# A change to a kernel

A Trainium2 kernel in raw Bass. Each change is traced through the code before it is run; then its result is given, and at the end why.

## The inputs

From the reference program:

~~~python
kernel_name = 'mk_decoder_postln_d1_seqx_r4_9c2466'
~~~

The reference program's inputs, by name, type and shape:

~~~text
x: float32 [4, 512, 512]
ctx_1024: float32 [4, 512, 256]
L0_attn_Wq: float32 [512, 512]
L0_attn_bq: float32 [512]
L0_attn_Wk: float32 [512, 512]
L0_attn_bk: float32 [512]
L0_attn_Wv: float32 [512, 512]
L0_attn_bv: float32 [512]
L0_attn_Wo: float32 [512, 512]
L0_attn_bo: float32 [512]
L0_xattn_Wq: float32 [128, 256]
L0_xattn_bq: float32 [128]
L0_xattn_Wk: float32 [128, 256]
L0_xattn_bk: float32 [128]
L0_ffn_w_gate: float32 [2048, 512]
L0_ffn_w_up: float32 [2048, 512]
L0_ffn_w_down: float32 [512, 2048]
~~~

## The kernel

This version passes the check below. Parts that the changes do not touch are left out, as marked.

~~~python
from contextlib import ExitStack
import numpy as np
import concourse.bass as bass
from concourse import mybir
F32 = mybir.dt.float32
F32R = mybir.dt.float32r
ALU = mybir.AluOpType
ACT = mybir.ActivationFunctionType
AX = mybir.AxisListType
P = 128
B, S, E = 4, 512, 512
H, D = 16, 32
CTX, DK = 256, 128
HID = 2048
ST = S // P
KT = E // P
CT = CTX // P
G = H // 4
TILES = 16
PROBS = 4
SLOTS = G * TILES
HT = HID // P
EPS = 1e-5
MASKED = -1e30
LAG = 3
ROW = (3, 2, 0, 1)
SWAP = [i ^ 1 for i in range(32)]
FIRST = TILES + 3
PLAN = {("r", 0): 21, ("v", 2): 22, ("t", 2): 27, ("q", 3): 27, ("k", 3): 31, ("v", 3): 35, ("r", 1): 39,
        ("t", 3): 41, ("q", 4): 47, ("k", 4): 51, ("r", 2): 55, ("v", 4): 56, ("t", 4): 61, ("q", 5): 61,
        ("k", 5): 65, ("r", 3): 69, ("v", 5): 70, ("t", 5): 75, ("q", 6): 75, ("k", 6): 79}
SPLIT_X = (39, 40, 41, 42)
OUTPUT = {73: 0, 75: 1, 77: 2, 79: 3}
def plan(turn):
    if turn == "first":
        return {(kind, g - G): t - SLOTS for (kind, g), t in PLAN.items() if t >= SLOTS and kind != "r"}
    return {(kind, g): t for (kind, g), t in PLAN.items() if turn == "loop" or g < G}
def halves(turn, later):
    keys = [(("q", 1), PLAN["q", G + 1] - SLOTS)] + list(plan("first").items()) + list(plan("loop").items())
    keys = [((kind, g), t + later) for (kind, g), t in keys if kind in "qk" and (turn != "last" or g < G)]
    return [(key, t) for key, t in keys if t in span(turn)]
def span(turn):
    return range(FIRST) if turn == "first" else range(FIRST, FIRST + SLOTS)
class Count:
    def __init__(self, sem, per, base=0):
        self.sem, self.per, self.base = sem, per, base
    def at(self, b, k):
        return b * self.per + (self.base + k)
def passed(eng, b, count):
    if not isinstance(b, int):
        eng.sem_inc(count.sem, 1)
def attention_phase(nc, ctx, d, x1_dram):
    def sb(name, shape, dt=F32):
        return ctx.enter_context(nc.sbuf_tensor(name, shape, dt))
    def sem(name, per=0, base=0):
        return Count(ctx.enter_context(nc.semaphore(name)), per, base)
    w_hi = sb("w_hi", [P, 3 * G, KT, P], F32R)
    w_lo = sb("w_lo", [P, 3 * G, KT, P], F32R)
    wo_hi = sb("wo_hi", [P, KT, E], F32R)
    wo_lo = sb("wo_lo", [P, KT, E], F32R)
    x_raw = sb("x_raw", [P, KT, S])
    xT_hi = sb("xT_hi", [P, KT, S], F32R)
    xT_lo = sb("xT_lo", [P, KT, S], F32R)
    res = sb("res", [P, ST, E])
    qs = sb("qs", [P, 2, 4, S], F32R)
    ks = sb("ks", [P, 2, 4, S], F32R)
    raw = sb("raw", [P, 2, S])
    swp = sb("swp", [P, S])
    rot = sb("rot", [P, S])
    qk_hi = sb("qk_hi", [P, 2, S], F32R)
    qk_lo = sb("qk_lo", [P, 2, S], F32R)
    vT = sb("vT", [P, S])
    vg = sb("vg", [P, 2, ST, P])
    prob = sb("prob", [P, PROBS, S])
    pT = sb("pT", [P, 4, 10 * P])
    nmax = sb("nmax", [P, 2, TILES])
    rsum = sb("rsum", [P, 2, ST, 4])
    rrec = sb("rrec", [P, TILES])
    rb = sb("rb", [P, ST, 4, D])
    o = sb("heads", [P, S])
    oT_hi = sb("oT_hi", [P, G, S], F32R)
    oT_lo = sb("oT_lo", [P, G, S], F32R)
    cos = sb("cos", [P, S])
    sin = sb("sin", [P, S])
    mask = sb("mask", [P, S])
    ident = sb("ident", [P, P])
    bcol = sb("bcol", [P, 3 * G])
    bo = sb("bo", [P, E])
    stats = sb("stats", [P, ST, 6])
    mv = sb("mv", [P, ST, 2])
    rstd = sb("rstd", [P, ST])
    veps = sb("veps", [P, ST])
    mhalf = sb("mhalf", [P, 1])
    def w_stage(c):
        if c < G - 1:
            return pT[:].rearrange("p h n -> p (h n)")[:, 3 * KT * P * c:3 * KT * P * (c + 1)]
        return res[:].rearrange("p s e -> p (s e)")[:, 0:3 * KT * P if c < G else KT * E]
    pj = ctx.enter_context(nc.psum_tensor("pj", [P, 2, S], F32))
    ps = ctx.enter_context(nc.psum_tensor("ps", [P, 2, S], F32))
    pa = ctx.enter_context(nc.psum_tensor("pa", [P, S], F32))
    pb = ctx.enter_context(nc.psum_tensor("pb", [P, S], F32))
    pc = ctx.enter_context(nc.psum_tensor("pc", [P, S], F32))
    pv = ctx.enter_context(nc.psum_tensor("pv", [P, S], F32))
    scratch = nc.dram_tensor("qk_scratch", (4 * P, S), F32, kind="Internal").ap()
    WEIGHTED = [(0, 0, 1, 6), (0, 1, 1, 8), (1, 1, 1, 9), (0, 2, 2, 0), (1, 2, 2, 2), (2, 2, 2, 4), (3, 3, 1, 7)]
    const_in = sem("const_in")
    sp_passed, dve_passed, pool_passed = (sem(f"{n}_passed") for n in ("sp", "dve", "pool"))
    w_in = [sem(f"w_in{c}") for c in range(G + 1)]
    w_hi_done, w_lo_done = sem("w_hi_done"), sem("w_lo_done")
    x_in = sem("x_in", 16, 16)
    xhi_done = sem("xhi_done", KT, KT)
    xlo_done = sem("xlo_done", KT, KT)
    pj_full = sem("pj_full", len(PLAN), 10)
    pj_moved = sem("pj_moved", len(PLAN), 10)
    swap_done = sem("swap_done", 2 * G, 2)
    sin_done = sem("sin_done", 2 * G, 2)
    cos_done = sem("cos_done", 2 * G, 2)
    rot_done = sem("rot_done", 2 * G, 2)
    qkhi_done = sem("qkhi_done", 2 * G, 2)
    qklo_done = sem("qklo_done", 2 * G, 2)
    stored = sem("stored", 64 * G, 64)
    stacked = sem("stacked", 128 * G, 128)
    s_done = sem("s_done", SLOTS)
    max_done = sem("max_done", SLOTS)
    exp_done = sem("exp_done", SLOTS)
    t_done = sem("t_done", SLOTS)
    a_moved, b_moved, c_moved = (sem(f"{n}_moved", H) for n in "abc")
    rec_done = sem("rec_done", G)
    rb_done = sem("rb_done", G)
    av_done = sem("av_done", G)
    o_done = sem("o_done", G)
    ohi_done, olo_done = sem("ohi_done", G), sem("olo_done", G)
    wo_done = sem("wo_done", ST)
    res_in = sem("res_in", 16)
    res_done = sem("res_done", ST)
    z_done = sem("z_done", ST)
    stats_done = sem("stats_done", ST)
    mv_done = sem("mv_done", ST)
    rstd_done = sem("rstd_done", ST)
    veps_done = sem("veps_done", ST)
    x1_done = sem("x1_done", ST)
    x1_stored = sem("x1_stored", 16, 16)
    half_done = sem("half_done")
    before = [("q", 0), ("k", 0), ("v", 0), ("t", 0), ("q", 1)] + list(plan("first"))
    USES = {turn: {key: n for n, key in enumerate(plan(turn))} | {key: n - len(before) for n, key in enumerate(before)}
            for turn in ("loop", "last")}
    USES["first"] = USES["loop"]
    def wait_moved(eng, b, turn, kind, g):
        eng.wait_ge(pj_moved.sem, pj_moved.at(b, USES[turn][kind, g] + 1))
    block = ctx.enter_context(nc.Block())
    @block.sync
    def _(sp):
        sp.dma_start(x_raw[:], d["xT"][0:P, :]).then_inc(x_in.sem, 16)
        sp.dma_start(w_stage(0), d["w_qkv"][0:P, :]).then_inc(w_in[0].sem, 16)
        for dst, name in ((bcol, "bcol"), (cos, "cos"), (sin, "sin"), (ident, "ident"), (mask, "mask")):
# ... lines 156 to 162 left out
        def stack(b, g):
            for u in range(2):
                m = 2 * (g - 1) + u
                rows = 2 * u * P
                if g and not u:
                    sp.wait_ge(stacked.sem, stacked.at(b, 128 * (g - 1)))
                    passed(sp, b, sp_passed)
# ... lines 170 to 183 left out
        def turn(b, kind):
            stack(b, 2)
            if kind == "loop":
                sp.wait_ge(xhi_done.sem, xhi_done.at(b, 0))
                passed(sp, b, sp_passed)
                sp.wait_ge(xlo_done.sem, xlo_done.at(b, 0))
                passed(sp, b, sp_passed)
                sp.dma_start(x_raw[:], d["xT"][bass.ts(b + 1, P), :]).then_inc(x_in.sem, 16)
            sp.wait_ge(x1_stored.sem, x1_stored.at(b, 0))
            passed(sp, b, sp_passed)
            sp.dma_start(res[:], d["x"][bass.ts(b, P), :]).then_inc(res_in.sem, 16)
            for g in range(3, G + 2 if kind == "loop" else G):
                stack(b, g)
            sp.wait_ge(x1_done.sem, x1_done.at(b, ST))
# ... lines 198 to 204 left out
        with sp.Fori(0, B - 1) as b:
            turn(b, "loop")
        turn(B - 1, "last")
        sp.wait_ge(x1_stored.sem, x1_stored.at(B - 1, 16))
    @block.tensor
    def _(pe):
        def open_pj(b, turn, key):
            n = USES[turn][key]
            if n >= 2 - len(before):
                pe.wait_ge(pj_moved.sem, pj_moved.at(b, n - 1))
            return n % 2
        def close(mm, count):
            mm.then_inc(count.sem, 1)
        def projection(b, turn, kind, g, k):
            if k == 0:
                open_pj(b, turn, (kind, g))
                if kind == "q" and g in (0, G):
                    pe.wait_ge(xhi_done.sem, xhi_done.at(b, 0 if g < G else KT))
                    pe.wait_ge(xlo_done.sem, xlo_done.at(b, 0 if g < G else KT))
            bank = USES[turn][kind, g] % 2
            tile = 3 * (g % G) + "qkv".index(kind)
            for part, (w, x) in enumerate(((w_hi, xT_hi), (w_lo, xT_hi), (w_hi, xT_lo))):
                mm = pe.matmul(pj[:, bank, :], w[:, tile, k, :], x[:, k, :],
                               start=(part == 0 and k == 0), stop=(part == 2 and k == KT - 1))
            if k == KT - 1:
                close(mm, pj_full)
        def values(b, turn, g):
            bank = open_pj(b, turn, ("t", g))
            wait_moved(pe, b, turn, "v", g)
            for s in range(ST):
                mm = pe.transpose(pj[:, bank, s * P:(s + 1) * P], vT[:, s * P:(s + 1) * P], ident[:])
            close(mm, pj_full)
        def recips(b, turn, g):
            bank = open_pj(b, turn, ("r", g))
            pe.wait_ge(rb_done.sem, rb_done.at(b, g + 1))
            for s in range(ST):
                mm = pe.transpose(pj[:, bank, s * P:(s + 1) * P], rb[:, s, :, :].rearrange("p r d -> p (r d)"), ident[:])
            close(mm, pj_full)
        def scores(b, t):
            g, r, s = t // TILES, t % TILES // ST, ROW[t % ST]
            if t % TILES == 0:
                pe.wait_ge(stacked.sem, stacked.at(b, 128 * g))
            if t >= 2:
                pe.wait_ge(max_done.sem, max_done.at(b, t - 1))
            w = max(2, s + 1) * P
            close(pe.matmul(ps[:, t % 2, 0:w], qs[:, g % 2, r, s * P:(s + 1) * P], ks[:, g % 2, r, 0:w],
                            start=True, stop=True), s_done)
        def transposes(b, t):
            h, s = t // ST, ROW[t % ST]
            pe.wait_ge(exp_done.sem, exp_done.at(b, t + 1))
            if h and s:
                moved = (c_moved, b_moved, a_moved)[s - 1]
                pe.wait_ge(moved.sem, moved.at(b, h))
            for k in range(s + 1):
                dst = (pb, pc, pb, pa)[s]
                c = (k if s else 3) * P
                mm = pe.transpose(dst[:, c:c + P], prob[:, t % PROBS, k * P:(k + 1) * P], ident[:])
            close(mm, t_done)
        def weighted(b, turn, g):
            for moved in (a_moved, b_moved, c_moved):
                pe.wait_ge(moved.sem, moved.at(b, 4 * g + 4))
            wait_moved(pe, b, turn, "t", g)
            if g:
                pe.wait_ge(o_done.sem, o_done.at(b, g))
            for k, s, n, at in WEIGHTED:
                for r in range(4):
                    mm = pe.matmul(pv[D * r:D * r + D, s * P:(s + n) * P], vg[:, g % 2, k, D * r:D * r + D],
                                   pT[:, r, at * P:(at + n) * P], start=(k == 0), stop=(k == s + n - 1),
                                   tile_position=(0, D * r))
            close(mm, av_done)
        def output(b, s, part):
# ... lines 276 to 283 left out
            for k in range(KT // 2 * part, KT // 2 * (part + 1)):
                for p, (w, x) in enumerate(((wo_hi, oT_hi), (wo_lo, oT_hi), (wo_hi, oT_lo))):
                    mm = pe.matmul(pv[:], x[:, k, s * P:(s + 1) * P], w[:, k, :],
                                   start=(p == 0 and k == 0), stop=(p == 2 and k == KT - 1))
            if part:
                close(mm, wo_done)
        def slots(b, turn):
            end = SLOTS if turn == "last" else FIRST + SLOTS
            for t in span(turn):
                if t < end:
                    scores(b, t)
                for (kind, g), first in plan(turn).items():
                    if kind in "qkv" and first <= t < first + 4:
                        projection(b, turn, kind, g, t - first)
                    elif kind == "t" and t == first:
                        values(b, turn, g)
                    elif kind == "r" and t == first:
                        recips(b, turn, g)
                if LAG <= t < end + LAG:
                    transposes(b, t - LAG)
                if turn != "first" and t % TILES == 3 and t // TILES <= G:
                    weighted(b, turn, t // TILES - 1)
                if turn != "first":
                    for part in range(2):
                        if t - part in OUTPUT:
                            output(b, OUTPUT[t - part], part)
        def load_wait(c):
            pe.wait_ge(w_hi_done.sem, c)
            pe.wait_ge(w_lo_done.sem, c)
        load_wait(1)
        for kind in "qkv":
            for k in range(KT):
                projection(0, "first", kind, 0, k)
        pe.wait_ge(const_in.sem, 16 * 6)
        values(0, "first", 0)
        load_wait(2)
        for k in range(KT):
            projection(0, "first", "q", 1, k)
        load_wait(G)
        slots(0, "first")
        with pe.Fori(0, B - 1) as b:
            slots(b, "loop")
        slots(B - 1, "last")
    @block.scalar
    def _(act):
        def w_half(c):
            act.wait_ge(w_in[c].sem, 16)
            dst = w_hi[:, 3 * c:3 * c + 3, :, :] if c < G else wo_hi[:]
            flat = "p a k m -> p (a k m)" if c < G else "p k m -> p (k m)"
            act.copy(dst.rearrange(flat), w_stage(c)).then_inc(w_hi_done.sem, 1)
        def x_half(b, k, first=False):
            if not first and k == 0:
                n = USES["loop"]["v", G - 1]
                act.wait_ge(pj_full.sem, pj_full.at(b, n + 1))
                act.wait_ge(x_in.sem, x_in.at(b, 16))
            act.copy(xT_hi[:, k, :], x_raw[:, k, :]).then_inc(xhi_done.sem, 1)
        def from_pj(b, turn, kind, g):
            n = USES[turn][kind, g]
            act.wait_ge(pj_full.sem, pj_full.at(b, n + 1))
            src = pj[:, n % 2, :]
            if kind in "qk":
                u = "qk".index(kind)
                m = 2 * (g - 1) + u
                if g:
                    act.wait_ge(swap_done.sem, swap_done.at(b, m - 1))
                    act.wait_ge(cos_done.sem, cos_done.at(b, m - 1))
                ins = act.activation(raw[:, u, :], src, ACT.Identity, bias=bcol[:, 3 * (g % G) + u:3 * (g % G) + u + 1])
            elif kind == "v":
                ins = act.activation(vT[:], src, ACT.Identity, bias=bcol[:, 3 * (g % G) + 2:3 * (g % G) + 3])
            elif kind == "t":
                if g >= 2:
                    act.wait_ge(av_done.sem, av_done.at(b, g - 1))
                ins = act.copy(vg[:, g % 2, :, :].rearrange("p s m -> p (s m)"), src)
            else:
                if g:
                    act.wait_ge(olo_done.sem, olo_done.at(b, g))
                ins = act.copy(o[:], src)
            ins.then_inc(pj_moved.sem, 1)
        def qk_half(b, u, g):
            m = 2 * (g - 1) + u
            act.wait_ge(rot_done.sem, rot_done.at(b, m + 1))
            if g:
                act.wait_ge(stored.sem, stored.at(b, 64 * (g - 1)))
            act.copy(qk_hi[:, u, :], rot[:]).then_inc(qkhi_done.sem, 1)
        def exp(b, t):
            g, i, s = t // TILES, t % TILES, ROW[t % ST]
            w = (s + 1) * P
            act.wait_ge(max_done.sem, max_done.at(b, t + 1))
            act.activation(prob[:, t % PROBS, 0:w], prob[:, t % PROBS, 0:w], ACT.Exp, bias=nmax[:, g % 2, i:i + 1], scale=-1.0,
                           accum_out=rsum[:, g % 2, s, i // ST:i // ST + 1]).then_inc(exp_done.sem, 1)
        def move_a(b, h):
            if h >= 4:
                act.wait_ge(av_done.sem, av_done.at(b, h // 4))
            act.wait_ge(t_done.sem, t_done.at(b, ST * h + 1))
            act.copy(pT[:, h % 4, 0:8 * P].rearrange("p (k u m) -> p u k m", u=2, m=P)[:, 1, :, :],
                     pa[:].rearrange("p (k m) -> p k m", m=P)).then_inc(a_moved.sem, 1)
        def o_half(b, g):
            act.wait_ge(o_done.sem, o_done.at(b, g + 1))
            act.copy(oT_hi[:, g, :], o[:]).then_inc(ohi_done.sem, 1)
        def slots(b, turn):
            end = SLOTS if turn == "last" else FIRST + SLOTS
            for t in span(turn):
                if t < end:
                    exp(b, t)
                if t % ST == 0 and ST <= t < end + ST:
                    move_a(b, t // ST - 1)
                for (kind, g), first in plan(turn).items():
                    if t == first + (3 if kind in "qkv" else 0):
                        from_pj(b, turn, kind, g)
                for (kind, g), first in halves(turn, 6):
                    if t == first:
                        qk_half(b, "qk".index(kind), g)
                for g in range(G):
                    if turn != "first" and t == PLAN["r", g] + 2:
                        o_half(b, g)
                if turn == "loop" and t in SPLIT_X:
                    x_half(b, SPLIT_X.index(t))
        act.wait_ge(x_in.sem, 16)
        for k in range(KT):
            x_half(0, k, True)
        w_half(0)
        act.wait_ge(const_in.sem, 16 * 6)
        for u in range(2):
            from_pj(0, "first", "qk"[u], 0)
        w_half(1)
        qk_half(0, 0, 0)
        from_pj(0, "first", "v", 0)
        qk_half(0, 1, 0)
        from_pj(0, "first", "t", 0)
        from_pj(0, "first", "q", 1)
        for c in range(2, G + 1):
            w_half(c)
        slots(0, "first")
        with act.Fori(0, B - 1) as b:
            slots(b, "loop")
        slots(B - 1, "last")
    @block.vector
    def _(dve):
        def w_half(c):
            dve.wait_ge(w_hi_done.sem, c + 1)
            hi, lo = (w_hi[:, 3 * c:3 * c + 3, :, :], w_lo[:, 3 * c:3 * c + 3, :, :]) if c < G else (wo_hi[:], wo_lo[:])
            flat = "p a k m -> p (a k m)" if c < G else "p k m -> p (k m)"
            dve.tensor_tensor(lo.rearrange(flat), w_stage(c), hi.rearrange(flat).bitcast(F32),
                              ALU.subtract).then_inc(w_lo_done.sem, 1)
        def rotate(b, turn, u, g):
            m = 2 * (g - 1) + u
            wait_moved(dve, b, turn, "qk"[u], g)
            if g or u:
                dve.wait_ge(rot_done.sem, rot_done.at(b, m))
            passed(dve, b, dve_passed)
            dve.stream_shuffle(swp[:], raw[:, u, :], SWAP).then_inc(swap_done.sem, 1)
            dve.wait_ge(swap_done.sem, swap_done.at(b, m + 1))
            dve.tensor_tensor(swp[:], swp[:], sin[:], ALU.mult).then_inc(sin_done.sem, 1)
        def row_max(b, t):
            g, i, s = t // TILES, t % TILES, ROW[t % ST]
            w = (s + 1) * P
            dve.wait_ge(s_done.sem, s_done.at(b, t + 1))
            if t >= PROBS:
                dve.wait_ge(t_done.sem, t_done.at(b, t + 1 - PROBS))
            passed(dve, b, dve_passed)
            dve.tensor_tensor_reduce(prob[:, t % PROBS, 0:w], ps[:, t % 2, 0:w], mask[:, S - w:S], -D ** -0.5, 3e38,
                                     ALU.add, ALU.min, accum_out=nmax[:, g % 2, i:i + 1]).then_inc(max_done.sem, 1)
        def move_b(b, h):
            if h >= 4:
                dve.wait_ge(av_done.sem, av_done.at(b, h // 4))
            dve.wait_ge(t_done.sem, t_done.at(b, ST * h + 3))
            dve.tensor_copy(pT[:, h % 4, 0:8 * P].rearrange("p (k u m) -> p u k m", u=2, m=P)[:, 0, :, :],
                            pb[:].rearrange("p (k m) -> p k m", m=P)).then_inc(b_moved.sem, 1)
        def move_c(b, h):
            dve.wait_ge(t_done.sem, t_done.at(b, ST * h + 4))
            dve.tensor_copy(pT[:, h % 4, 8 * P:10 * P], pc[:, 0:2 * P]).then_inc(c_moved.sem, 1)
        def recips(b, g):
            dve.wait_ge(exp_done.sem, exp_done.at(b, TILES * (g + 1)))
            dve.reciprocal(rrec[:], rsum[:, g % 2, :, :].rearrange("p s r -> p (s r)")).then_inc(rec_done.sem, 1)
            dve.wait_ge(rec_done.sem, rec_done.at(b, g + 1))
            dve.tensor_copy(rb[:], rrec[:].rearrange("p (s r) -> p s r", r=4).unsqueeze(3)
                            .to_broadcast([P, ST, 4, D])).then_inc(rb_done.sem, 1)
        def normalize(b, turn, g):
            dve.wait_ge(av_done.sem, av_done.at(b, g + 1))
            wait_moved(dve, b, turn, "r", g)
            dve.tensor_tensor(o[:], pv[:], o[:], ALU.mult).then_inc(o_done.sem, 1)
        def summed(b, s):
            if s == 0:
                dve.wait_ge(res_done.sem, res_done.at(b, ST))
            dve.wait_ge(wo_done.sem, wo_done.at(b, s + 1))
            dve.tensor_tensor(res[:, s, :], pv[:], res[:, s, :], ALU.add).then_inc(z_done.sem, 1)
        def moments(b, s):
            dve.wait_ge(z_done.sem, z_done.at(b, s + 1))
            dve.bn_stats(stats[:, s, :], res[:, s, :]).then_inc(stats_done.sem, 1)
            dve.wait_ge(stats_done.sem, stats_done.at(b, s + 1))
            passed(dve, b, dve_passed)
            dve.bn_aggr(mv[:, s, :], stats[:, s, :]).then_inc(mv_done.sem, 1)
        def layer_norm(b, s):
            dve.wait_ge(rstd_done.sem, rstd_done.at(b, s + 1))
            dve.tensor_scalar(res[:, s, :], res[:, s, :], mv[:, s, 0:1], rstd[:, s:s + 1],
                              ALU.subtract, ALU.mult).then_inc(x1_done.sem, 1)
        def slots(b, turn):
            end = SLOTS if turn == "last" else FIRST + SLOTS
            for t in span(turn):
                if t < end:
                    row_max(b, t)
                if t % ST == 1 and ST <= t < end + ST:
                    move_b(b, t // ST - 1)
                if t % ST == 2 and ST <= t < end + ST:
                    move_c(b, t // ST - 1)
                if turn != "first" and t % TILES == 3 and t // TILES <= G:
                    recips(b, t // TILES - 1)
                for (kind, g), first in halves(turn, 4):
                    if t == first:
                        rotate(b, turn, "qk".index(kind), g)
                if turn == "first":
                    continue
                for g in range(G):
                    if t == PLAN["r", g] + 1:
                        normalize(b, turn, g)
                if t - 1 in OUTPUT:
                    summed(b, OUTPUT[t - 1])
                if t - 2 in OUTPUT:
                    moments(b, OUTPUT[t - 2])
                if t - 4 in OUTPUT:
                    layer_norm(b, OUTPUT[t - 4])
            if turn != "first":
                layer_norm(b, ST - 1)
        w_half(0)
        dve.wait_ge(const_in.sem, 16 * 6)
        rotate(0, "first", 0, 0)
        rotate(0, "first", 1, 0)
        for c in range(1, G + 1):
            w_half(c)
        slots(0, "first")
        with dve.Fori(0, B - 1) as b:
            slots(b, "loop")
        slots(B - 1, "last")
    @block.gpsimd
    def _(pool):
        def x_half(b, k, first=False):
            pool.wait_ge(xhi_done.sem, k + 1 if first else xhi_done.at(b, k + 1))
            pool.tensor_tensor(xT_lo[:, k, :], x_raw[:, k, :], xT_hi[:, k, :].bitcast(F32),
                               ALU.subtract).then_inc(xlo_done.sem, 1)
        def rotate(b, turn, u, g):
            m = 2 * (g - 1) + u
            wait_moved(pool, b, turn, "qk"[u], g)
            if g or u:
                pool.wait_ge(qklo_done.sem, qklo_done.at(b, m))
            pool.tensor_tensor(rot[:], raw[:, u, :], cos[:], ALU.mult).then_inc(cos_done.sem, 1)
            pool.wait_ge(cos_done.sem, cos_done.at(b, m + 1))
            pool.wait_ge(sin_done.sem, sin_done.at(b, m + 1))
            pool.tensor_tensor(rot[:], rot[:], swp[:], ALU.add).then_inc(rot_done.sem, 1)
            pool.wait_ge(qkhi_done.sem, qkhi_done.at(b, m + 1))
            pool.tensor_tensor(qk_lo[:, u, :], rot[:], qk_hi[:, u, :].bitcast(F32),
                               ALU.subtract).then_inc(qklo_done.sem, 1)
        def o_half(b, g):
            pool.wait_ge(ohi_done.sem, ohi_done.at(b, g + 1))
            pool.tensor_tensor(oT_lo[:, g, :], o[:], oT_hi[:, g, :].bitcast(F32),
                               ALU.subtract).then_inc(olo_done.sem, 1)
        def residual(b):
            pool.wait_ge(res_in.sem, res_in.at(b, 16))
            for s in range(ST):
                pool.tensor_tensor(res[:, s, :], res[:, s, :], bo[:], ALU.add).then_inc(res_done.sem, 1)
        def root(b, s):
            pool.wait_ge(mv_done.sem, mv_done.at(b, s + 1))
            passed(pool, b, pool_passed)
            pool.tensor_scalar(veps[:, s:s + 1], mv[:, s, 1:2], EPS, None, ALU.add).then_inc(veps_done.sem, 1)
            pool.wait_ge(veps_done.sem, veps_done.at(b, s + 1))
            pool.tensor_tensor(rstd[:, s:s + 1], veps[:, s:s + 1], mhalf[:], ALU.pow).then_inc(rstd_done.sem, 1)
        def slots(b, turn):
            for t in span(turn):
                for (kind, g), first in halves(turn, 4):
                    if t == first:
                        rotate(b, turn, "qk".index(kind), g)
                if turn == "first":
                    continue
                for g in range(G):
                    if t == PLAN["r", g] + 2:
                        o_half(b, g)
                if turn == "loop" and t in SPLIT_X:
                    x_half(b, SPLIT_X.index(t))
                if t == PLAN["q", G]:
                    residual(b)
                if t - 2 in OUTPUT:
                    root(b, OUTPUT[t - 2])
        pool.memset(mhalf[:], -0.5).then_inc(half_done.sem, 1)
        for k in range(KT):
            x_half(0, k, True)
        pool.wait_ge(const_in.sem, 16 * 6)
        rotate(0, "first", 0, 0)
        rotate(0, "first", 1, 0)
        pool.wait_ge(half_done.sem, 1)
        slots(0, "first")
        with pool.Fori(0, B - 1) as b:
            slots(b, "loop")
        slots(B - 1, "last")
NR = 4
BESIDE = {0: [("ctx", 0)], 1: [("qk", 0)], 2: [("e", 0), ("e", 1)], 3: [("e", 2), ("e", 3)],
          4: [("a", 0), ("a", 1)], 5: [("a", 2), ("a", 3)], 6: [("t", 0), ("t", 1)], 7: [("t", 2), ("t", 3)],
          8: [("m", 0)], 9: [("m", 1)], 10: [("m", 2)], 11: [("m", 3)]}
def feed_forward_phase(nc, ctx, d, x1_dram, out):
    def sb(name, shape, dt=F32):
        return ctx.enter_context(nc.sbuf_tensor(name, shape, dt))
    def sem(name, per=0, base=0):
        return Count(ctx.enter_context(nc.semaphore(name)), per, base)
    f_raw = sb("f_raw", [P, NR, 2 * KT * P + E])
    gu_hi = sb("gu_hi", [P, 2, 2, KT, P], F32R)
    gu_lo = sb("gu_lo", [P, 2, 2, KT, P], F32R)
    dn_hi = sb("dn_hi", [P, 2, E], F32R)
    dn_lo = sb("dn_lo", [P, 2, E], F32R)
    c_raw = sb("c_raw", [P, CT, S])
    c_hi = sb("c_hi", [P, CT, S], F32R)
    c_lo = sb("c_lo", [P, CT, S], F32R)
    p_raw = sb("p_raw", [P, 2, CT, DK])
    p_hi = sb("p_hi", [P, 2, CT, DK], F32R)
    p_lo = sb("p_lo", [P, 2, CT, DK], F32R)
    pbias = sb("pbias", [P, 2])
    qk = sb("cqk", [P, 2, S])
    qk_hi = sb("cqk_hi", [P, 2, S], F32R)
    qk_lo = sb("cqk_lo", [P, 2, S], F32R)
    e = sb("e", [P, KT, S])
    att_hi = sb("att_hi", [P, KT, S], F32R)
    att_lo = sb("att_lo", [P, KT, S], F32R)
    emax = sb("emax", [P, KT])
    nemax = sb("nemax", [P, KT])
    esum = sb("esum", [P, KT])
    erec = sb("erec", [P, KT])
    x = sb("x12", [P, ST, E])
    x1T_hi = sb("x1T_hi", [P, KT, S], F32R)
    x1T_lo = sb("x1T_lo", [P, KT, S], F32R)
    x2T_hi = sb("x2T_hi", [P, KT, S], F32R)
    x2T_lo = sb("x2T_lo", [P, KT, S], F32R)
    fin = sb("fin", [P, ST, E])
    th = sb("th", [P, S])
    half = sb("half", [P, S])
    gated = sb("gated", [P, S])
    g_hi = sb("g_hi", [P, 2, S], F32R)
    g_lo = sb("g_lo", [P, 2, S], F32R)
    ident = sb("ident2", [P, P])
    mhalf = sb("mhalf2", [P, 1])
    one = sb("one", [P, 1])
    stats, mv, veps, rstd = ([sb(f"{n}{k}", [P, ST, w]) for k in (2, 3)]
                             for n, w in (("stats", 6), ("mv", 2), ("veps", 1), ("rstd", 1)))
    pg = ctx.enter_context(nc.psum_tensor("pg", [P, S], F32))
    pu = ctx.enter_context(nc.psum_tensor("pu", [P, S], F32))
    pd = ctx.enter_context(nc.psum_tensor("pd", [P, ST, E], F32))
    px = ctx.enter_context(nc.psum_tensor("px", [P, 2, S], F32))
    const_in = sem("const2_in")
    sp_passed, dve_passed, pool_passed = (sem(f"{n}_passed2") for n in ("sp", "dve", "pool"))
    p_hi_done, p_lo_done = sem("p_hi_done"), sem("p_lo_done")
    half_done = sem("half2_done")
    x1_in = sem("x1_in", 16, 16)
    c_in = sem("c_in", 16, 16)
    chi_done, clo_done = sem("chi_done", 1, 1), sem("clo_done", 1, 1)
    qk_full, qk_moved = sem("cqk_full", 2, 2), sem("cqk_moved", 2, 2)
    qkhi_done, qklo_done = sem("cqkhi_done", 2, 2), sem("cqklo_done", 2, 2)
    e_full = sem("e_full", KT, KT)
    emax_done, nemax_done = sem("emax_done", KT, KT), sem("nemax_done", KT, KT)
    e_done = sem("e_done", KT, KT)
    erec_done, att_done = sem("erec_done", KT, KT), sem("att_done", KT, KT)
    a_full = sem("a_full", KT, KT)
    ahi_done, alo_done = sem("ahi_done", KT, KT), sem("alo_done", KT, KT)
    t1_full, t1hi_done, t1lo_done = (sem(n, ST, ST) for n in ("t1_full", "t1hi_done", "t1lo_done"))
    t2_full, t2hi_done, t2lo_done = (sem(n, ST, ST) for n in ("t2_full", "t2hi_done", "t2lo_done"))
    m_full = sem("m_full", ST, ST)
    raw_in = [sem(f"raw_in{n}", 16 * HT // NR) for n in range(NR)]
    guhi_done, gulo_done = sem("guhi_done", HT), sem("gulo_done", HT)
    dnhi_done, dnlo_done = sem("dnhi_done", HT), sem("dnlo_done", HT)
    g_full, u_full, d_full = sem("g_full", HT), sem("u_full", HT), sem("d_full", HT)
    th_done, half_done3, gated_done = sem("th_done", HT), sem("gate_read", HT), sem("gated_done", HT)
    ghi_done, glo_done = sem("ghi_done", HT), sem("glo_done", HT)
    fin_in = sem("fin_in", 16)
    out_done = sem("out_done", 16)
    z_done = [sem("z2_done", ST, ST), sem("z3_done", ST, 1)]
    stats_done, mv_done, veps_done, rstd_done, ln_done = (
        [sem(f"{n}{k}_done", ST, (ST, 0)[k - 2]) for k in (2, 3)] for n in ("stats", "mv", "veps", "rstd", "ln"))
    block = ctx.enter_context(nc.Block())
    @block.sync
    def _(sp):
        def context(b):
            sp.dma_start(c_raw[:], d["cT"][bass.ts(b + 1, P), :]).then_inc(c_in.sem, 16)
        def features(b):
            sp.dma_start(x[:], x1_dram[bass.ts(b + 1, P), :]).then_inc(x1_in.sem, 16)
        def weights(c):
            sp.dma_start(f_raw[:, c % NR, :], d["w_ffn"][c * P:(c + 1) * P, :]).then_inc(raw_in[c % NR].sem, 16)
        def batch(b, last):
            if not last:
                sp.wait_ge(chi_done.sem, chi_done.at(b, 0))
                passed(sp, b, sp_passed)
                sp.wait_ge(clo_done.sem, clo_done.at(b, 0))
                passed(sp, b, sp_passed)
                context(b)
            sp.wait_ge(ln_done[0].sem, ln_done[0].at(b, 0))
            sp.dma_start(fin[:], x[:]).then_inc(fin_in.sem, 16)
            sp.wait_ge(fin_in.sem, fin_in.at(b, 16))
            passed(sp, b, sp_passed)
            if not last:
                sp.wait_ge(t2lo_done.sem, t2lo_done.at(b, 0))
                passed(sp, b, sp_passed)
                features(b)
            for j in range(HT - NR if last else HT):
# ... lines 681 to 699 left out
    def _(pe):
        def close(mm, count):
            mm.then_inc(count.sem, 1)
        def three(dst, n, stationary, moving, first=True, final=True):
            for part, (a, c) in enumerate(((0, 0), (1, 0), (0, 1))):
                for k in range(n):
                    mm = pe.matmul(dst, stationary(k)[a], moving(k)[c], start=(first and part == 0 and k == 0),
                                   stop=(final and part == 2 and k == n - 1))
            return mm
        def transposed(b, full, s, bank, src=x):
            for k in range(KT):
                mm = pe.transpose(px[:, bank, k * P:(k + 1) * P], src[:, s, k * P:(k + 1) * P], ident[:])
            close(mm, full)
        def beside(b, kind, n):
            if kind == "qk":
                pe.wait_ge(clo_done.sem, clo_done.at(b, 1))
                pe.wait_ge(chi_done.sem, chi_done.at(b, 1))
# ... lines 717 to 776 left out
        def down(b, j):
            if j == 0:
                pe.wait_ge(z_done[1].sem, z_done[1].at(b, 0))
            pe.wait_ge(dnhi_done.sem, dnhi_done.at(b, j + 1))
            pe.wait_ge(dnlo_done.sem, dnlo_done.at(b, j + 1))
            pe.wait_ge(ghi_done.sem, ghi_done.at(b, j + 1))
            pe.wait_ge(glo_done.sem, glo_done.at(b, j + 1))
            for s in range(ST):
                cols = slice(s * P, (s + 1) * P)
                mm = three(pd[:, s, :], 1, lambda k: (g_hi[:, j % 2, cols], g_lo[:, j % 2, cols]),
                           lambda k: (dn_hi[:, j % 2, :], dn_lo[:, j % 2, :]), j == 0, j == HT - 1)
            close(mm, d_full)
        def batch(b, last):
            for j in range(HT):
                hidden(b, j, 0)
                hidden(b, j, 1)
                if not last:
                    for kind, n in BESIDE.get(j, []):
                        beside(b, kind, n)
                    if j == HT - 1:
                        beside(b, "u", 0)
                if j:
                    down(b, j - 1)
            down(b, HT - 1)
# ... lines 801 to 811 left out
    def _(act):
        def gu_half(b, j):
            act.wait_ge(raw_in[j % NR].sem, raw_in[j % NR].at(b, 16 * (j // NR + 1)))
            if j >= 2:
                act.wait_ge(u_full.sem, u_full.at(b, j - 1))
            act.copy(gu_hi[:, j % 2, :, :, :].rearrange("p u k m -> p (u k m)"),
                     f_raw[:, j % NR, 0:2 * KT * P]).then_inc(guhi_done.sem, 1)
        def dn_half(b, j):
            if j >= 2:
                act.wait_ge(d_full.sem, d_full.at(b, j - 1))
            act.copy(dn_hi[:, j % 2, :], f_raw[:, j % NR, 2 * KT * P:]).then_inc(dnhi_done.sem, 1)
        def t_half(b, full, done, dst, s):
            act.wait_ge(full.sem, full.at(b, s + 1))
            act.copy(dst[:, :, s * P:(s + 1) * P], px[:, s % 2, :].rearrange("p (k m) -> p k m", m=P)).then_inc(done.sem, 1)
        def beside(b, steps):
            for kind, n in steps:
                if kind == "ctx":
                    act.wait_ge(c_in.sem, c_in.at(b, 16))
                    act.copy(c_hi[:].rearrange("p k s -> p (k s)"), c_raw[:].rearrange("p k s -> p (k s)")).then_inc(chi_done.sem, 1)
                elif kind == "qk":
                    for u in range(2):
                        act.wait_ge(qk_full.sem, qk_full.at(b, u + 1))
                        act.activation(qk[:, u, :], px[:, u, :], ACT.Identity, bias=pbias[:, u:u + 1]).then_inc(qk_moved.sem, 1)
                    for u in range(2):
                        act.wait_ge(qk_moved.sem, qk_moved.at(b, u + 1))
                        act.copy(qk_hi[:, u, :], qk[:, u, :]).then_inc(qkhi_done.sem, 1)
                elif kind == "e":
                    act.wait_ge(nemax_done.sem, nemax_done.at(b, n + 1))
# ... lines 840 to 845 left out
        def transposed(b):
            for s in range(ST):
                t_half(b, t2_full, t2hi_done, x2T_hi, s)
        def batch(b, last):
            for j in range(HT):
# ... lines 851 to 855 left out
                if more:
                    gu_half(b, j + 1)
                if j == HT - 1 and not last:
                    transposed(b)
                act.wait_ge(gated_done.sem, gated_done.at(b, j + 1))
# ... lines 861 to 879 left out
    def _(dve):
        def gu_half(b, j):
            dve.wait_ge(guhi_done.sem, guhi_done.at(b, j + 1))
            if j >= 2:
                dve.wait_ge(u_full.sem, u_full.at(b, j - 1))
            flat = "p u k m -> p (u k m)"
            dve.tensor_tensor(gu_lo[:, j % 2, :, :, :].rearrange(flat), f_raw[:, j % NR, 0:2 * KT * P],
                              gu_hi[:, j % 2, :, :, :].rearrange(flat).bitcast(F32), ALU.subtract).then_inc(gulo_done.sem, 1)
        def dn_half(b, j):
            dve.wait_ge(dnhi_done.sem, dnhi_done.at(b, j + 1))
            if j >= 2:
                dve.wait_ge(d_full.sem, d_full.at(b, j - 1))
            dve.tensor_tensor(dn_lo[:, j % 2, :], f_raw[:, j % NR, 2 * KT * P:], dn_hi[:, j % 2, :].bitcast(F32),
                              ALU.subtract).then_inc(dnlo_done.sem, 1)
        def t_half(b, hi_done, done, hi, lo, s):
            cols = slice(s * P, (s + 1) * P)
            dve.wait_ge(hi_done.sem, hi_done.at(b, s + 1))
            dve.tensor_tensor(lo[:, :, cols], px[:, s % 2, :].rearrange("p (k m) -> p k m", m=P),
                              hi[:, :, cols].bitcast(F32), ALU.subtract).then_inc(done.sem, 1)
        def summed(b, which, full, src, dst, s, n):
            z, st, m = z_done[which], stats_done[which], mv_done[which]
            dve.wait_ge(full.sem, full.at(b, n))
            dve.tensor_tensor(dst[:, s, :], src, dst[:, s, :], ALU.add).then_inc(z.sem, 1)
            dve.wait_ge(z.sem, z.at(b, s + 1))
            dve.bn_stats(stats[which][:, s, :], dst[:, s, :]).then_inc(st.sem, 1)
            dve.wait_ge(st.sem, st.at(b, s + 1))
            passed(dve, b, dve_passed)
            dve.bn_aggr(mv[which][:, s, :], stats[which][:, s, :]).then_inc(m.sem, 1)
        def normalized(b, which, dst, s):
            dve.wait_ge(rstd_done[which].sem, rstd_done[which].at(b, s + 1))
            dve.tensor_scalar(dst[:, s, :], dst[:, s, :], mv[which][:, s, 0:1], rstd[which][:, s, :],
                              ALU.subtract, ALU.mult).then_inc(ln_done[which].sem, 1)
        def beside(b, steps):
            for kind, n in steps:
# ... lines 914 to 930 left out
        def after(b, steps):
            for kind, n in steps:
                if kind == "m":
                    normalized(b, 0, x, n)
        def transposed(b):
            for s in range(ST):
                t_half(b, t2hi_done, t2lo_done, x2T_hi, x2T_lo, s)
        def batch(b, last):
            for j in range(HT):
# ... lines 940 to 950 left out
                dve.scalar_tensor_tensor(gated[:], half[:], 0.5, pu[:], ALU.mult, ALU.mult).then_inc(gated_done.sem, 1)
                if j == HT - 1 and not last:
                    transposed(b)
                if not last:
# ... lines 955 to 967 left out
        dve.tensor_tensor(p_lo[:].rearrange(flat), p_raw[:].rearrange(flat), p_hi[:].rearrange(flat).bitcast(F32),
                          ALU.subtract).then_inc(p_lo_done.sem, 1)
        gu_half(0, 0)
        dn_half(0, 0)
# ... lines 972 to 979 left out
    def _(pool):
        def root(b, which, s):
            pool.wait_ge(mv_done[which].sem, mv_done[which].at(b, s + 1))
            passed(pool, b, pool_passed)
            pool.tensor_scalar(veps[which][:, s, :], mv[which][:, s, 1:2], EPS, None, ALU.add).then_inc(veps_done[which].sem, 1)
            pool.wait_ge(veps_done[which].sem, veps_done[which].at(b, s + 1))
            pool.tensor_tensor(rstd[which][:, s, :], veps[which][:, s, :], mhalf[:], ALU.pow).then_inc(rstd_done[which].sem, 1)
        def beside(b, steps):
            for kind, n in steps:
                if kind == "ctx":
                    pool.wait_ge(chi_done.sem, chi_done.at(b, 1))
                    pool.tensor_tensor(c_lo[:].rearrange("p k s -> p (k s)"), c_raw[:].rearrange("p k s -> p (k s)"),
                                       c_hi[:].rearrange("p k s -> p (k s)").bitcast(F32), ALU.subtract).then_inc(clo_done.sem, 1)
                elif kind == "qk":
                    for u in range(2):
                        pool.wait_ge(qkhi_done.sem, qkhi_done.at(b, u + 1))
                        pool.tensor_tensor(qk_lo[:, u, :], qk[:, u, :], qk_hi[:, u, :].bitcast(F32),
                                           ALU.subtract).then_inc(qklo_done.sem, 1)
                elif kind == "m":
                    root(b, 0, n)
        def batch(b, last):
            for j in range(HT):
                pool.wait_ge(ghi_done.sem, ghi_done.at(b, j + 1))
                if j >= 2:
                    pool.wait_ge(d_full.sem, d_full.at(b, j - 1))
                pool.tensor_tensor(g_lo[:, j % 2, :], gated[:], g_hi[:, j % 2, :].bitcast(F32),
                                   ALU.subtract).then_inc(glo_done.sem, 1)
                if not last:
                    beside(b, BESIDE.get(j, []))
            for s in range(ST):
                root(b, 1, s)
        pool.memset(mhalf[:], -0.5).then_inc(half_done.sem, 1)
        pool.wait_ge(half_done.sem, 1)
# ... lines 1013 to 1017 left out
def layouts(a):
    def tiles(w):
        return w.reshape(-1, P, w.shape[1]).transpose(1, 0, 2)
    pos = np.arange(S, dtype=np.float32)
    theta = np.power(np.float32(10000.0), -np.arange(0, D, 2, dtype=np.float32) / D)
    angle = pos[None, :] * np.tile(np.repeat(theta, 2), 4)[:, None]
    sign = np.tile(np.array([-1.0, 1.0], np.float32), P // 2)[:, None]
# ... lines 1025 to 1028 left out
    return {
# ... lines 1030 to 1037 left out
        "cT": a["ctx_1024"].reshape(B, S, CT, P).transpose(0, 3, 2, 1).reshape(B * P, CT * S),
        "w_ctx": np.stack([tiles(a[f"L0_xattn_W{n}"].T) for n in "qk"]).transpose(1, 0, 2, 3).reshape(P, 2 * CT * DK),
        "bctx": np.stack([a["L0_xattn_bq"], a["L0_xattn_bk"]]).T,
        "w_ffn": np.concatenate(
# ... lines 1042 to 1045 left out
def decoder_layer(nc, d, out):
    x1_dram = nc.dram_tensor("x1_scratch", (B * P, ST * E), F32, kind="Internal").ap()
    with ExitStack() as ctx:
        attention_phase(nc, ctx, d, x1_dram)
    with ExitStack() as ctx:
        feed_forward_phase(nc, ctx, d, x1_dram, out)
def kernel(**inputs):
# ... lines 1053 to 1056 left out
    for name, a in layouts({k: np.asarray(v) for k, v in inputs.items()}).items():
        a = np.ascontiguousarray(a)
        arrays[f"in_{name}"] = a
        d[name] = nc.dram_tensor(f"in_{name}", a.shape, F32, kind="ExternalInput").ap()
    out = nc.dram_tensor("out", (B * P, ST * E), F32, kind="ExternalOutput").ap()
# ... lines 1062 to 1065 left out
~~~

## The check

Each version is built for the chip and then run in the instruction-level simulator with its race detector on. The run must end, and the outputs must be finite and agree with the reference within bounds. A version can fail by a data race, a semaphore race, a deadlock, NaN or inf, wrong values, a read of memory that it has not written, or a refusal by the build. The simulator fills memory that was never written with NaN and refuses most reads of bytes that still belong to an earlier tile.

## Change 1, to the kernel above

~~~diff
--- before.py
+++ after.py
@@ -27,10 +27,10 @@
 SWAP = [i ^ 1 for i in range(32)]
 FIRST = TILES + 3
 PLAN = {("r", 0): 21, ("v", 2): 22, ("t", 2): 27, ("q", 3): 27, ("k", 3): 31, ("v", 3): 35, ("r", 1): 39,
-        ("t", 3): 41, ("q", 4): 47, ("k", 4): 51, ("r", 2): 55, ("v", 4): 56, ("t", 4): 61, ("q", 5): 61,
-        ("k", 5): 65, ("r", 3): 69, ("v", 5): 70, ("t", 5): 75, ("q", 6): 75, ("k", 6): 79}
+        ("t", 3): 41, ("q", 4): 44, ("k", 4): 48, ("v", 4): 52, ("r", 2): 56, ("t", 4): 58, ("q", 5): 60,
+        ("k", 5): 64, ("r", 3): 68, ("v", 5): 69, ("t", 5): 74, ("q", 6): 75, ("k", 6): 79}
 SPLIT_X = (39, 40, 41, 42)
-OUTPUT = {73: 0, 75: 1, 77: 2, 79: 3}
+OUTPUT = {71: 0, 73: 1, 75: 2, 77: 3}
 def plan(turn):
     if turn == "first":
         return {(kind, g - G): t - SLOTS for (kind, g), t in PLAN.items() if t >= SLOTS and kind != "r"}
@@ -394,7 +394,7 @@
                     if t == first:
                         qk_half(b, "qk".index(kind), g)
                 for g in range(G):
-                    if turn != "first" and t == PLAN["r", g] + 2:
+                    if turn != "first" and t == PLAN["r", g] + 1:
                         o_half(b, g)
                 if turn == "loop" and t in SPLIT_X:
                     x_half(b, SPLIT_X.index(t))
@@ -462,6 +462,10 @@
             dve.wait_ge(av_done.sem, av_done.at(b, g + 1))
             wait_moved(dve, b, turn, "r", g)
             dve.tensor_tensor(o[:], pv[:], o[:], ALU.mult).then_inc(o_done.sem, 1)
+        def x_half(b, k):
+            dve.wait_ge(xhi_done.sem, xhi_done.at(b, k + 1))
+            dve.tensor_tensor(xT_lo[:, k, :], x_raw[:, k, :], xT_hi[:, k, :].bitcast(F32),
+                              ALU.subtract).then_inc(xlo_done.sem, 1)
         def summed(b, s):
             if s == 0:
                 dve.wait_ge(res_done.sem, res_done.at(b, ST))
@@ -493,6 +497,8 @@
                         rotate(b, turn, "qk".index(kind), g)
                 if turn == "first":
                     continue
+                if turn == "loop" and t - 1 in SPLIT_X[1::2]:
+                    x_half(b, SPLIT_X.index(t - 1))
                 for g in range(G):
                     if t == PLAN["r", g] + 1:
                         normalize(b, turn, g)
@@ -502,8 +508,6 @@
                     moments(b, OUTPUT[t - 2])
                 if t - 4 in OUTPUT:
                     layer_norm(b, OUTPUT[t - 4])
-            if turn != "first":
-                layer_norm(b, ST - 1)
         w_half(0)
         dve.wait_ge(const_in.sem, 16 * 6)
         rotate(0, "first", 0, 0)
@@ -529,6 +533,8 @@
             pool.wait_ge(cos_done.sem, cos_done.at(b, m + 1))
             pool.wait_ge(sin_done.sem, sin_done.at(b, m + 1))
             pool.tensor_tensor(rot[:], rot[:], swp[:], ALU.add).then_inc(rot_done.sem, 1)
+        def qk_half(b, u, g):
+            m = 2 * (g - 1) + u
             pool.wait_ge(qkhi_done.sem, qkhi_done.at(b, m + 1))
             pool.tensor_tensor(qk_lo[:, u, :], rot[:], qk_hi[:, u, :].bitcast(F32),
                                ALU.subtract).then_inc(qklo_done.sem, 1)
@@ -548,26 +554,30 @@
             pool.tensor_tensor(rstd[:, s:s + 1], veps[:, s:s + 1], mhalf[:], ALU.pow).then_inc(rstd_done.sem, 1)
         def slots(b, turn):
             for t in span(turn):
+                if turn != "first" and t - 2 in OUTPUT:
+                    root(b, OUTPUT[t - 2])
                 for (kind, g), first in halves(turn, 4):
                     if t == first:
                         rotate(b, turn, "qk".index(kind), g)
+                for (kind, g), first in halves(turn, 6):
+                    if t == first:
+                        qk_half(b, "qk".index(kind), g)
                 if turn == "first":
                     continue
+                if turn == "loop" and t in SPLIT_X[::2]:
+                    x_half(b, SPLIT_X.index(t))
                 for g in range(G):
-                    if t == PLAN["r", g] + 2:
+                    if t == PLAN["r", g] + 1:
                         o_half(b, g)
-                if turn == "loop" and t in SPLIT_X:
-                    x_half(b, SPLIT_X.index(t))
                 if t == PLAN["q", G]:
                     residual(b)
-                if t - 2 in OUTPUT:
-                    root(b, OUTPUT[t - 2])
         pool.memset(mhalf[:], -0.5).then_inc(half_done.sem, 1)
         for k in range(KT):
             x_half(0, k, True)
         pool.wait_ge(const_in.sem, 16 * 6)
-        rotate(0, "first", 0, 0)
-        rotate(0, "first", 1, 0)
+        for u in range(2):
+            rotate(0, "first", u, 0)
+            qk_half(0, u, 0)
         pool.wait_ge(half_done.sem, 1)
         slots(0, "first")
         with pool.Fori(0, B - 1) as b:
~~~

### Trace

1. The diff, hunk by hunk.
 - `PLAN`: q4 47→44, k4 51→48, v4 56→52 and now listed before r2 (55→56), t4 61→58, q5 61→60, k5 65→64, r3 69→68, v5 70→69, t5 75→74. This touches the `pj` banks, `pj_full`, `pj_moved`, and every slot derived from the plan.
 - `OUTPUT`: keys become 71, 73, 75, 77. This touches `pv`, `res`, `stats`, `mv`, `x1_done`.
 - ACT: `o_half` moves from r+2 to r+1.
 - DVE: new `x_half` for k=1 at slot 41 and k=3 at slot 43, writing `xT_lo` and incrementing `xlo_done`. The trailing `layer_norm(b, ST - 1)` is removed.
 - Pool: `qk_half` is split from `rotate` and runs at +6, `root` comes first in the slot, `x_half` keeps k=0 (39) and k=2 (41), `o_half` is at r+1, and the prologue is regrouped.

2. Is the order of `pj` uses still the dict order? PE windows are r0 21, v2 22-25, t2 27, q3 27-30, k3 31-34, v3 35-38, r1 39, t3 41, q4 44-47, k4 48-51, v4 52-55, r2 56, t4 58, q5 60-63, k5 64-67, r3 68, v5 69-72, t5 74, q6 75-78, k6 79-82. The closes rise in list order, so the n-th `pj_full` increment belongs to use n and bank n%2. No two accumulation groups overlap. The last window ends at 82, the last slot of `range(19, 83)`.

3. `open_pj` waits for use n-2 to be moved. ACT moves projections at first+3 and transposes at first. Among the tight cases are v5 at 69 (needs k5, moved at 67), t4 at 58 (v4, 55), q6 at 75 (v5, 72) and r3 at 68 (q5, 63). Every needed move is in an earlier ACT slot, so no cycle arises here. `vT` is written for v4 at 55 and read by t4 at 58 behind `wait_moved`; v5 rewrites it at 72, after t4 on PE.

4. The first turn: `plan("first")` keeps entries with t≥64 except r, giving k1 0, v1 5, t1 10, q2 11, k2 15. q5 at 60 is below 64 and appears as the explicit ("q", 1). `before` has 10 keys, which matches base 10. Across the back edge `rotate` needs k2, with USES -1; k6 is n=19, and 19-20 = -1. `weighted(b, 0)` uses t0 = -7, while t4 (n=12) is -8 relative to the next batch, so its wait covers one use more, q5, moved at 63. That is stricter and already met.

5. Pool `rotate` waits `qklo_done.at(b, m)`. Could its own `qk_half` come later in Pool's program? Rotates in the loop are at 19, 31, 35, 48, 52, 64, 68, 79; halves are at 21, 33, 37, 50, 54, 66, 70, 81. In the first turn, rotates are at 0, 4, 15 and halves at 2, 6, 17. They alternate everywhere, including across 81 → 83 (=19). In the prologue, u=1 waits `at(0,-1)` = 1, which `qk_half(0, 0, 0)` gives.

6. Is `rot` overwritten while read? ACT reads it at +6 and increments `qkhi_done`. Pool's half waits on that, then increments `qklo_done`, on which the next rotate waits. `qk_lo[:, u]` is written after `qkhi_done`, and ACT first waited for `stored.at(b, 64 * (g - 1))`. `swp` is rewritten by DVE after `rot_done.at(b, m)`. The chain holds without the old adjacency.

7. Pool `root` now precedes rotate. At slot 79 it waits `mv_done` 4. DVE slot 79 runs `rotate` for q6 first, which needs `pj_moved` from ACT slot 78 and `rot_done` of k5, both past; DVE does not need Pool's q6 rotate. Then `moments(b, 3)` runs and Pool goes on. At slot 81 DVE's `layer_norm(3)` waits on `rstd` from Pool slot 79. No cycle.

8. The removed trailing `layer_norm`: t-4 gives slots 75, 77, 79, 81, all within 82. `x1_done` still gains 4 per turn. SP reaches its `x1_done` wait after `stack(b, 5)`, whose k half is at 70. `summed` runs at 72, 74, 76, 78, and the second halves of `output` are on PE at the same slots.

9. Does `o_half` at r+1 lock? DVE `normalize` is at r+1, ACT waits `o_done` in the same slot, and Pool waits `ohi_done`. DVE slot r+1 needs scores(r+1), issued by PE in its slot r, and transposes(r-3), also issued by PE in slot r. The latter needs exp(r-3). None stands behind ACT's `o_half(r+1)`. At slot 40 ACT does o_half(1), then x_half(1), and DVE does nothing needing the latter before `normalize`. r2 at 56 waits for `olo_done` from Pool slot 40, and r3 at 68 for the one from slot 57.

10. Correction to one index in step 9: `if t < end: scores(b, t)` puts scores(r+1) in PE slot r+1, and `transposes(b, t - LAG)` puts transposes(r-3) in PE slot r. PE slot r+1 waits in turn only for `max_done` of slot r-1 and exp(r-2), so the result stands.

11. The new DVE `x_half`. Writers of `xT_lo[:, 1]` and `xT_lo[:, 3]` before it: the Pool prologue or the previous DVE turn. Readers: projections up to v3, closed at 38. ACT x_half(0) waits `pj_full` for v3 and `x_in`, then increments `xhi_done`; DVE waits for k+1. The read of new `x_raw` and the overwrite are both ordered through ACT. PE at 44 waits `xlo_done.at(b, KT)`, and DVE's last increment is at 43, which waits only on PE slot 43 and ACT slot 42. No cycle.

12. `xlo_done` now has two incrementers. Can a wait be met by a partial set? In the loop, waits are at 4b+4 (SP) and 4b+8 (PE), always multiples of 4. For b=0: the prologue gives 4, Pool 39/41 and DVE 41/43 give 8. No wait stands at 5 to 7. Can an increment of turn b+1 stand in for one of turn b? ACT must first see the new `x_in`, and SP issues that DMA only after its `xlo_done` wait for the full earlier count; ACT also waits for PE's next v3, behind PE's own wait. All four increments are therefore needed each time. The order of the Pool and DVE increments within a turn is free, but no wait observes it.

13. Operand legality: a DVE `tensor_tensor` with two SBUF inputs starting at partition 0, the same quadrant, so the Trainium skill's vector engine hang condition for inputs in different quadrants does not arise. Sharing ports with Pool costs only time.

14. `res`: Pool's `residual` moves to 44 and waits `res_in`. That DMA follows `x1_stored.at(b, 0)` and `stack(b, 2)` (half at 21). `summed(0)` waits `res_done`.

15. `pv`: weighted(0) of the next turn has no `o_done` wait, but `b_moved` for h=3 comes from DVE slot 81 (=17), after summed(3) at 78. weighted(3) is at 67, `normalize` at 69, output at 71.

16. `output` and `stack` are partly left out, so their waits on `ohi_done`, `olo_done`, `z_done` and on readers of `qs`/`ks` are unseen. In the shifted plan q4 closes at 47 after scores(47), and q5 at 63 after scores(63), so for these two even PE order protects those buffers; the Trainium skill's tensor engine page says matmuls complete in program order.

17. Weighing: no certain fault appears. The riskiest new access is DVE's write of `xT_lo` with a shared `xlo_done`. It is closed by `xhi_done.at(b, k + 1)` behind ACT's `pj_full` wait and by waits only on full multiples of `KT`. The remaining doubt is how the detector treats unordered increments by two engines, and the omitted waits. The forecast is a pass.

Verdict before the run: it passes the check (chance of passing: 82 in 100).

### Result

The version passed the check.

## Why change 1 passed

A near version deadlocked:

~~~text
DeadlockException: Deadlock detected!
simulate(): machine quiescent with 38 timeline(s) still parked — deadlock:
  core 0 I-2180: parked on SemWait { wait: SyncWait { sync_type: semaphore, id: 114, ant_name: Some("pj_full"), wait_mode: sem_ge_imm, wait_value: Some(3), wait_reg: None }, receive_overhead_ns: 8 }
  core 0 I-2947: parked on SemWait { wait: SyncWait { sync_type: semaphore, id: 115, ant_name: Some("pj_moved"), wait_mode: sem_ge_imm, wait_value: Some(2), wait_reg: None }, receive_overhead_ns: 7 }
[cut]
~~~

From that version to this one:

~~~diff
--- before.py
+++ after.py
@@ -28,6 +28,6 @@
 FIRST = TILES + 3
 PLAN = {("r", 0): 21, ("v", 2): 22, ("t", 2): 27, ("q", 3): 27, ("k", 3): 31, ("v", 3): 35, ("r", 1): 39,
-        ("t", 3): 41, ("q", 4): 44, ("k", 4): 48, ("v", 4): 52, ("r", 2): 56, ("t", 4): 58, ("q", 5): 59,
-        ("k", 5): 63, ("r", 3): 68, ("v", 5): 69, ("t", 5): 74, ("q", 6): 75, ("k", 6): 79}
+        ("t", 3): 41, ("q", 4): 44, ("k", 4): 48, ("v", 4): 52, ("r", 2): 56, ("t", 4): 58, ("q", 5): 60,
+        ("k", 5): 64, ("r", 3): 68, ("v", 5): 69, ("t", 5): 74, ("q", 6): 75, ("k", 6): 79}
 SPLIT_X = (39, 40, 41, 42)
 OUTPUT = {71: 0, 73: 1, 75: 2, 77: 3}
@@ -509,6 +509,4 @@
                 if t - 4 in OUTPUT:
                     layer_norm(b, OUTPUT[t - 4])
-            if turn != "first":
-                layer_norm(b, ST - 1)
         w_half(0)
         dve.wait_ge(const_in.sem, 16 * 6)
~~~

The plan could most easily have broken at the turn boundary. `plan("first")` keeps only entries with `t >= SLOTS`, and `SLOTS` is 4 × 16 = 64. `("k", 5): 64` just qualifies and becomes k1 at slot 0. With v1, t1, q2 and k2 that makes five keys, so `before` has ten, the base given in `sem("pj_full", len(PLAN), 10)` and in `pj_moved`. Of the entries for g = 5 and g = 6, only q5, at 60, may lie below 64, because ("q", 1) is listed by hand.

The near version had `("k", 5): 63`. k1 drops out and `before` has nine keys, against a base of 10. q0 gets use -9, so ACT waits `pj_full` ≥ 2; k0 gets -8 and waits ≥ 3. PE closes q0 and k0, which makes 2. Its v0, use -7, meets `n >= 2 - len(before)` and waits `pj_moved` ≥ 2. ACT has moved only q0 and is parked on `pj_full` ≥ 3. These are the two waits in the message. The rule comes from the code.

The trailing `layer_norm(b, ST - 1)` lies behind this deadlock. With `77: 3` the loop already normalizes tile 3 at 81, so the trailing call would have normalized it twice and added a fifth `x1_done` increment (not run).

On a chip. No chip run of this version is shown, and a pass in the simulator leaves that open.

The trace in hindsight. Step 4 decided it: k1 at slot 0, and "`before` has 10 keys, which matches base 10"; step 8 settles the removed trailing call. Step 9 says `scores(r+1)` is "issued by PE in its slot r"; it is slot r+1, as step 10 corrects. Step 10's "waits in turn only for `max_done` of slot r-1 and exp(r-2)" is false: at r+1 = 40, `transposes` handles score 37, whose `ROW` is 2, and also waits `b_moved`. The conclusion survives. The pass settles the doubt in step 17 about increments of `xlo_done` by two engines in the simulator only. Step 16 names the left-out parts of `output` and `stack`, and the verdict still leans on their unseen waits.

To carry over. When a pipelined schedule's slots are shifted, recount which entries fall on each side of the turn boundary and compare the number of prologue uses with the hard-coded semaphore base; also recheck any call that was added after the loop for a slot past its end.
